# A change to a kernel

A Trainium2 kernel in raw Bass. Each change is traced through the code before it is run; then its result is given, and at the end why.

## The inputs

From the reference program:

~~~python
kernel_name = 'mk_adj_resnorm_d2_adj_r2_a623fd'
_drawn_inputs = setup_inputs
def setup_inputs(seed: int=0):
    np.random.seed(seed)
    _w = jnp.asarray
    def _rec_inputs():
        import jax
        import jax.numpy as jnp
        _gk = jax.random.key(seed)
        x = -0.000929 + 1 * jax.random.normal(jax.random.fold_in(_gk, 1), (8192, 64), jnp.float32)
        _a = jax.random.bernoulli(jax.random.fold_in(_gk, 2), 0.000488281, (8192, 8192))
        _a = jnp.logical_or(_a, jnp.swapaxes(_a, -1, -2))
        _a = jnp.logical_or(_a, jnp.eye(8192, dtype=bool))
        _af = _a.astype(jnp.float32)
        adj = _af
        return (x, adj)
    x, adj = _rec_inputs()
    def _L0_gnn_setup():
        import jax, jax.numpy as jnp
        import numpy as np
        N, D_IN, D_OUT = (8192, 64, 64)
        AVG_DEG = 32.0
        L2_EPS = 1e-12
        key = jax.random.key(seed)
        kx, ka, kw, kb = jax.random.split(key, 4)
        X = jax.random.normal(kx, (N, D_IN), dtype=jnp.float32)
        adj = (jax.random.uniform(ka, (N, N)) < AVG_DEG / N).astype(jnp.float32)
        bound = 1.0 / np.sqrt(2 * D_IN)
        W = jax.random.uniform(kw, (2 * D_IN, D_OUT), dtype=jnp.float32, minval=-bound, maxval=bound)
        b = jax.random.uniform(kb, (D_OUT,), dtype=jnp.float32, minval=-bound, maxval=bound)
        return {'X': X, 'adj': adj, 'W': W, 'b': b}
    _L0_gnn_all = _L0_gnn_setup()
    _L0_gnn_in = {k: v for k, v in _L0_gnn_all.items() if k in ('W', 'b')}
    del _L0_gnn_all
    def _L1_gnn_setup():
        import jax, jax.numpy as jnp
        import numpy as np
        N = 8192
        F = 64
        O = 64
        key = jax.random.key(seed)
        k1, k2, k3 = jax.random.split(key, 3)
        features = jax.random.normal(k1, (N, F), dtype=jnp.float32)
        adj = jax.random.uniform(k2, (N, N), dtype=jnp.float32)
        W = jax.random.normal(k3, (O, 2 * F), dtype=jnp.float32)
        return {'features': features, 'adj': adj, 'W': W}
    _L1_gnn_all = _L1_gnn_setup()
    _L1_gnn_in = {k: v for k, v in _L1_gnn_all.items() if k in ('W',)}
    del _L1_gnn_all
    return {'x': x, 'adj': adj, 'L0_gnn_W': _L0_gnn_in['W'], 'L0_gnn_b': _L0_gnn_in['b'], 'L1_gnn_W': _L1_gnn_in['W']}
def setup_inputs(seed=0):
    import zlib
    import numpy as np
    out = dict(_drawn_inputs(seed))
    spreads = {}
    factors = {'L0_gnn_b': 2.874}
    for name, (base, spread) in spreads.items():
        noise = np.random.default_rng([zlib.crc32(name.encode()), seed]).standard_normal(out[name].shape)
        drawn = base * np.exp(spread * noise) if base else spread * noise
        out[name] = jnp.asarray(drawn.astype(out[name].dtype))
    for name, factor in factors.items():
        out[name] = (out[name] * factor).astype(out[name].dtype)
    return out
~~~

## The kernel

This version passes the check below. Parts that the changes do not touch are left out, as marked.

~~~python
from contextlib import ExitStack
import concourse.bass as bass
from concourse import mybir
F32 = mybir.dt.float32
F16 = mybir.dt.float16
BF16 = mybir.dt.bfloat16
FP8 = mybir.dt.float8e4
U8 = mybir.dt.uint8
U16 = mybir.dt.uint16
U32 = mybir.dt.uint32
I32 = mybir.dt.int32
ALU = mybir.AluOpType
ACT = mybir.ActivationFunctionType
AX_X = mybir.AxisListType.X
N = 8192
F = 64
P = 128
NB = N // P
CH = 2048
NC = N // CH
CB = CH // P
R = 6
BR = 4
NE = NB // BR
START = [0, 12, 20, 28, 36, 44, 52]
LAG = 4
NQ = len(START)
W = 8
HP = 2 * F
XW = HP + 1
GW = HP + XW
PK = P // 8
PKW = PK // 4
TG = 8
NV = NB // TG
VR = 6
LATE = 5
BIT4 = 0x40404040
EPS = 1e-5
YS = 2.0 ** 11
GS = 2.0 ** 7
CS = 2 * YS
YSQ_MAX, YSQ_MIN = 1000.0 * YS * YS, 2.0 ** -14 * YS * YS
W_MAX = 7.9
ROUND = 8388608.0
def low(q):
    return max(0, START[q] - LAG)
def seg(slot):
    return max(q for q in range(NQ) if START[q] <= slot)
def row_seg(n):
    return seg(min(n + 1, NB - 1))
TAIL = low(NQ - 1)
WIDTH = [W] * (NQ - 1) + [NB - TAIL]
ROWS = [START[s + 1] - 1 for s in range(NQ - 1)] + [NB]
BASE = [sum(ROWS[t] * WIDTH[t] * PKW for t in range(s)) for s in range(NQ + 1)]
def piece(slot):
    q = seg(slot)
    end = START[q + 1] if q + 1 < NQ else NB
    j, steps = slot - START[q], end - START[q]
    return j * ROWS[q - 1] // steps, (j + 1) * ROWS[q - 1] // steps
PIECE = max(piece(n)[1] - piece(n)[0] for n in range(START[1], NB))
def turn(slot):
    return slot - START[1]
class Links:
    def __init__(self, eng, sem):
        self.eng, self.sem, self.n = eng, sem, 0
    def __call__(self, ins):
        self.n += 1
        ins.then_inc(self.sem, 1)
        self.eng.wait_ge(self.sem, self.n)
class LoopLinks:
    def __init__(self, eng, sem, settle, base):
        self.eng, self.sem, self.settle, self.base, self.n = eng, sem, settle, base, 0
    def __call__(self, ins):
        self.n += 1
        ins.then_inc(self.sem, 1)
        value = self.base + self.n
        if not isinstance(value, int):
            self.eng.compute_val(value)
            self.settle(self.eng)
        self.eng.wait_ge(self.sem, value)
    def at(self, base):
        self.base, self.n = base, 0
def gnn_kernel(nc, x, adj, w0, b0, w1, out):
    ctx = ExitStack()
    with ctx:
        def sb(name, shape, dt):
            return ctx.enter_context(nc.sbuf_tensor(name, shape, dt))
        def ps(name, shape, dt):
            return ctx.enter_context(nc.psum_tensor(name, shape, dt))
        def sem(name):
            return ctx.enter_context(nc.semaphore(name))
        a_in = sb("a_in", [P, R, CH], F32)
        e8 = sb("e8", [P, NC, CH], FP8)
        pk = sb("pk", [P, 2, NB * PK], U8)
        t_sb = sb("t_sb", [P, 2, NB, P], FP8)
# ... lines 97 to 127 left out
        scratch = store[:, BASE[NQ] - CB * F:BASE[NQ]].bitcast(F32).rearrange("p (b f) -> p b f", f=F)
        v_sb = a_in[:, :, :].rearrange("p c i -> p (c i)").bitcast(FP8).rearrange(
            "p (s b i) -> p s b i", s=VR, i=P)
        o_sb = e8[:, :, :].rearrange("p c i -> p (c i)").bitcast(F32).rearrange("p (s k f) -> p s k f", s=4, f=F)
        sqf = t_sb[:, 0, :, :].rearrange("p b i -> p (b i)").bitcast(F32).rearrange("p (s k f) -> p s k f", s=4, f=F)
        p_ps = ps("p_ps", [P, 2, 512], F32)
# ... lines 134 to 143 left out
        y_ps = [z_ps[:, :, :], u_banks[:, 1, :, :]]
        s_in = [sem(f"s_in{i}") for i in range(R)]
        s_x = [sem(f"s_x{q}") for q in range(NC)]
        s_w = sem("s_w")
# ... lines 148 to 157 left out
        s_ylo = sem("s_ylo")
        s_e = sem("s_e")
        s_half = sem("s_half")
        s_pps = sem("s_pps")
        s_pk = sem("s_pk")
        s_store = sem("s_store")
# ... lines 164 to 197 left out
        def words(ap):
            return ap.rearrange("p b i -> p (b i)").bitcast(U32).rearrange("p (b w) -> p b w", w=P // 4)
        pk_w = pk[:, :, :].rearrange("p s i -> p (s i)").bitcast(U32).rearrange("p (s w) -> p s w", s=2)
        def stored(s, row, rows):
            w = WIDTH[s] * PKW
            return store[:, BASE[s] + row * w:BASE[s] + (row + rows) * w]
        def lows(n):
            return low(row_seg(n))
        def batch_at(n, k):
            if n == BR + 1 + k:
                return 0
            return n // BR - 1 if n % BR == k and n // BR > 1 else None
        def quarters(n, c):
            if n < 2 or n == 2 and c == 0:
                return []
            if n < LATE:
                return [(n - 2, c - 1) if c else (n - 3, 3)]
            if n == LATE and c:
                return [(n - 2, 2 * c - 2), (n - 2, 2 * c - 1)] if c < 3 else [(n - 1, i) for i in range(3)]
            if n == LATE:
                return [(n - 3, 3)]
            return [(n - 1, c - 1) if c else (n - 2, 3)]
        def taken(n):
            if n < 3:
                return []
            return [n - 3] if n <= LATE else [n - 3, n - 2] if n == LATE + 1 else [n - 2]
# ... lines 224 to 234 left out
        GQ = NB // BR
# ... lines 236 to 252 left out
        def count(eng, value):
            if not isinstance(value, int):
                eng.compute_val(value)
            return value
        def settle(eng):
            eng.wait_ge(s_const, 1)
        def if_bad(eng, general):
            eng.wait_ge(s_flag, 1)
            verdict = eng.value_load(bad_i[0:1, 0:1], min_val=0, max_val=P)
            with eng.If(verdict != 0):
                for i in range(4):
                    eng.wait_ge(s_out[i], 16 * NV // 4)
                general()
        block = ctx.enter_context(nc.Block())
        @block.sync
        def _(sp):
            for n in range(NB):
                for c in range(NC):
                    t = n * NC + c
                    if t >= R:
                        sp.wait_ge(s_e, t - R + 1)
                        sp.wait_ge(s_half, t - R + 1)
                    sp.dma_start(a_in[:, t % R, :], adj_v[n, :, c * CH:(c + 1) * CH]).then_inc(s_in[t % R], 16)
            for g in range(NV):
                sp.wait_ge(s_o, g + 1)
# ... lines 278 to 280 left out
            def general_sp():
# ... lines 282 to 285 left out
                for layer in range(2):
                    with sp.Fori(0, NB) as n:
                        for c in range(NC):
                            sp.wait_ge(g_tps, n * GQ + (layer * NB * GQ + 1))
                            sp.dma_start(a_in[:, c, :], adj_v[bass.ds(n, 1), :, c * CH:(c + 1) * CH]
                                         .rearrange("a p c -> (a p) c")).then_inc(g_in[c], 16)
                with sp.Fori(0, NE) as e:
# ... lines 293 to 298 left out
        def _(pe):
            def pack_chunk(n, c):
                pe.wait_ge(s_e, n * NC + c + 1)
                if c % 2 == 0 and n:
                    pe.wait_ge(s_pk, (n - 1) * 2 + c // 2 + 1)
                for b in range(CB):
                    at = ((c % 2) * CB + b) * PK
                    last = nc.tensor.matmul(p_ps[:, c // 2, at:at + PK], e8[:, c, b * P:(b + 1) * P],
                                            pow_bf[:, :], start=True, stop=True)
                last.then_inc(s_pps, 1)
            def sum_quarter(n, i):
                if i == 0:
# ... lines 311 to 315 left out
                for b in range(i * CB, (i + 1) * CB):
                    at = 0 if b < lows(n) else HP
                    last = nc.tensor.matmul(s_ps[:, n % 2, at:GW], t_sb[:, n % 2, b, :], yg[:, b, at:GW],
                                            start=(b == 0), stop=False)
                if i == 3:
                    last = nc.tensor.matmul(s_ps[:, n % 2, HP:GW], id8[:, :], yg[:, n, HP:GW],
                                            start=False, stop=True)
                    last.then_inc(s_sum, 1)
            def catch_up(n, part):
# ... lines 325 to 336 left out
            def transpose_x(g):
                pe.wait_ge(s_x[g * NC // NE], 16)
                if g >= 2:
                    pe.wait_ge((s_xt, s_xtd)[g % 2], g // 2)
                for k in range(BR):
                    last = nc.tensor.transpose(xt_ps[g % 2][0:F, k, :], x_sb[:, g * BR + k, :], ident[:, :])
                last.then_inc(s_xtps, 1)
            def dense_x(g):
                pe.wait_ge((s_xt, s_xtd)[g % 2], g // 2 + 1)
                if g >= 2:
                    pe.wait_ge(s_ylo, g - 1)
                for k in range(BR):
                    last = nc.tensor.matmul(y_ps[g % 2][:, k, :], x_t[:, g % 2, k, :], wy_sb[:, :],
                                            start=True, stop=True)
                last.then_inc(s_yps, 1)
            def dense_products(src, w, bias):
                for k in range(BR):
                    last = nc.tensor.matmul(z_flat[:, k * F:(k + 1) * F], src[:, k, :], w[:, :],
                                            start=True, stop=not bias)
                    if bias:
                        last = nc.tensor.matmul(z_flat[:, k * F:(k + 1) * F], ones_f[0:1, :], b0_sb[0:1, :],
                                                start=False, stop=True)
                return last
            def transpose_h(e):
                pe.wait_ge(s_hn, e + 1)
                if e:
                    pe.wait_ge(s_ht, e)
                for k in range(BR):
                    last = nc.tensor.transpose(c_ps[0:F, k, :], y_sb[:, k, :], ident[:, :])
                last.then_inc(s_htps, 1)
            def dense_h(e):
                pe.wait_ge(s_ht, e + 1)
                if e == 0:
                    pe.wait_ge(s_w2, 1)
                else:
                    pe.wait_ge(s_acc, e)
                for k in range(BR):
                    last = nc.tensor.matmul(z_ps[:, k, :], h_t[:, k, :], w2_sb[:, :], start=True, stop=True)
                last.then_inc(s_gps, 1)
            def tail_sums(j):
                pe.wait_ge(s_v, j + 1)
                if j >= 3:
                    pe.wait_ge(s_vadd, j - 2)
                at = TAIL + (j // NV) * W
                for r in range(TG):
                    for b in range(W):
                        last = nc.tensor.matmul(v_ps[j % 3][:, r, :], v_sb[:, j % VR, r * W + b, :],
                                                yg[:, at + b, 0:HP], start=(b == 0), stop=(b == W - 1))
                last.then_inc(s_vps, 1)
            def general_pe():
                for t in (g_tps, g_use, g_catps):
                    pe.sem_inc(t, 1)
                for layer in range(2):
                    w, bias = ((w0_sb, True), (w1_sb, False))[layer]
                    def transpose_group(n, g):
                        if g % (GQ // NC) == 0:
                            pe.wait_ge(g_in[g * NC // GQ], n * 16 + (layer * NB + 1) * 16)
                        if g >= 2:
                            pe.wait_ge(g_tsb, n * GQ + (layer * NB * GQ + g))
                        for b in range(BR):
                            col = (g * BR + b) * P
                            last = nc.tensor.transpose(tf_ps[g % 2][:, b, :],
                                                       a_in[:, col // CH, col % CH:col % CH + P], ident[:, :])
                        last.then_inc(g_tps, 1)
                    pe.wait_ge(g_ready, layer * NE + 1)
# ... lines 402 to 433 left out
            for n in range(1, NB):
                begins, last_q = n == START[seg(n)], (low(seg(n)) - 1) // CB
                for c in range(NC):
                    pack_chunk(n, c)
                    if n in (1, 2):
                        for g in range(((n - 1) * NC + c) * 2, ((n - 1) * NC + c) * 2 + 2):
# ... lines 440 to 443 left out
                            dense_x(g)
                    if c == 1 and batch_at(n, 3) is not None:
                        transpose_h(batch_at(n, 3))
                    if c == 2 and batch_at(n, 3) is not None:
                        dense_h(batch_at(n, 3))
                    if begins and c == min(last_q, 1) + 1:
                        pe.wait_ge(s_glo, low(seg(n)) // BR)
# ... lines 451 to 479 left out
        def _(act):
# ... lines 481 to 484 left out
            act.dma_start(wy_sb[F:F + 1, 0:F], b0.unsqueeze(0)).then_inc(s_w, 16)
            halves = [a_in[:, i, :].bitcast(U16).rearrange("p (b two) -> p b two", two=2)[:, :, 1]
                      for i in range(R)]
            def sum_codes(n, c):
                t = n * NC + c
                act.wait_ge(s_in[t % R], 16 * (t // R + 1))
                if t >= 2:
                    act.wait_ge(s_half, t - 1)
                nc.scalar.activation(junk[:, t % 2, :], halves[t % R], ACT.Copy, scale=1.0 / 128,
                                     accum_out=half_sum[:, n, c:c + 1]).then_inc(s_half, 1)
            def take_packed(n, h):
                act.wait_ge(s_pps, n * NC + 2 * h + 2)
                if n >= 2:
                    act.wait_ge(s_t, n - 1)
                    act.wait_ge(s_store, n - 1)
                nc.scalar.copy(pk[:, n % 2, h * 512:(h + 1) * 512], p_ps[:, h, :]).then_inc(s_pk, 1)
            def take_sums(n):
                e, k = n // BR, n % BR
                act.wait_ge(s_sum, n + 1)
                if k == 0 and e >= 2:
                    act.wait_ge(s_acc, e - 1)
                    act.wait_ge(s_dcol, e - 1)
                at = 0 if lows(n) else HP
                nc.scalar.copy(agg[:, e % 2, k, at:GW], s_ps[:, n % 2, at:GW]).then_inc(s_agg, 1)
            def take_h(e):
                act.wait_ge(s_htps, e + 1)
                if e:
                    act.wait_ge(s_gps, e)
                nc.scalar.copy(h_t[:, :, :].rearrange("p k i -> p (k i)"),
                               c_ps[0:F, :, :].rearrange("p k i -> p (k i)")).then_inc(s_ht, 1)
            def take_g(e):
                act.wait_ge(s_gps, e + 1)
                nc.scalar.copy(g_hi[:, e * BR:(e + 1) * BR, :], z_ps[:, :, 0:F]).then_inc(s_ghi, 1)
            def take_xt(g):
                act.wait_ge(s_xtps, g + 1)
                if g >= 2:
                    act.wait_ge(s_yps, g - 1)
                else:
                    act.wait_ge(s_wy, 1)
                nc.scalar.copy(x_t[0:F, g % 2, :, :], xt_ps[g % 2][0:F, :, :]).then_inc(s_xt, 1)
            def take_y(g):
                act.wait_ge(s_yps, g + 1)
                nc.scalar.copy(y_hi[:, g * BR:(g + 1) * BR, :], y_ps[g % 2][:, :, F:2 * F]).then_inc(s_yhi, 1)
            def take_xs(part):
                for g in (2 * part, 2 * part + 1):
                    if g == 0:
                        take_xt(0)
                    if g % 2 and g + 1 < NE:
                        take_xt(g + 1)
                    take_y(g)
            def squares(g):
                act.wait_ge(s_vadd, NV + g + 1)
                if g >= 4:
                    act.wait_ge(s_fvar, g - 3)
                nc.scalar.activation(sqf[:, g % 4, :, :], acc[:, g * TG:(g + 1) * TG, :], ACT.Square
                                     ).then_inc(s_sq, 1)
            def finish(g):
                act.wait_ge(s_froot, g + 1)
                if g >= 4:
                    act.wait_ge(s_out[g % 4], 16)
                for k in range(TG):
                    n = g * TG + k
                    last = nc.scalar.activation(o_sb[:, g % 4, k, :], acc[:, n, :], ACT.Copy,
                                                scale=fvar[:, 1, n:n + 1])
                last.then_inc(s_o, 1)
            def general_act():
                act.sem_inc(g_tsb, 1)
                for layer in range(2):
                    with act.Fori(0, NB) as n:
                        for g in range(GQ):
                            act.wait_ge(g_tps, n * GQ + (layer * NB * GQ + g + 2))
                            if g >= 2:
                                act.wait_ge(g_use, n * GQ + (layer * NB * GQ + g))
                            else:
                                act.wait_ge(g_use, n * GQ + (layer * NB * GQ + 1))
                            nc.scalar.copy(g_t[:, g % 2, :, :], tf_ps[g % 2]).then_inc(g_tsb, 1)
                    with act.Fori(0, NE) as e:
                        b = e + layer * NE
                        act.wait_ge(g_catps, b + 2)
                        nc.scalar.copy(cat_t[:, :, :], c_ps[:, :, :]).then_inc(g_catt, 1)
                        act.wait_ge(g_zps, b + 1)
                        nc.scalar.activation(r_sb[:, :, :].rearrange("p k i -> p (k i)"), z_flat[:, 0:BR * F],
                                             ACT.Copy if layer else ACT.Relu).then_inc(g_z, 1)
            for n in range(NB):
                if n == 1:
                    act.wait_ge(s_w1t, 1)
                    nc.scalar.copy(w1_sb[:, :], c_ps[:, 0, 0:F])
                    nc.scalar.copy(w2_sb[:, 0:F], c_ps[0:F, 2, 0:F])
                    nc.scalar.copy(w2_sb[:, F:2 * F], c_ps[0:F, 1, 0:F]).then_inc(s_w1, 1)
                for c in range(NC):
                    sum_codes(n, c)
                    if n in (1, 2):
                        take_xs((n - 1) * NC + c)
                    if c == 0 and n:
                        take_packed(n - 1, 1)
                    if c == 1:
                        for r in taken(n):
                            take_sums(r)
                        if batch_at(n, 3) is not None:
                            take_h(batch_at(n, 3))
                    if c == 2:
                        take_packed(n, 0)
                        if batch_at(n, 3) is not None:
                            take_g(batch_at(n, 3))
            e = NE - 1
            take_packed(NB - 1, 1)
            take_sums(NB - 2)
            take_sums(NB - 1)
            take_h(e)
            take_g(e)
            for g in range(NV + 1):
                if g < NV:
                    squares(g)
                if g:
                    finish(g - 1)
            if_bad(act, general_act)
        @block.vector
        def _(dve):
            link = Links(dve, s_dve)
            bc = lambda t, k: t.unsqueeze(2).to_broadcast([P, k, F])
            dve.wait_ge(s_const, 1)
            link(nc.vector.tensor_copy(pow_f[:, :], ident[:, P - PK:P]))
            for g in range(6, -1, -1):
                link(nc.vector.scalar_tensor_tensor(out=pow_f[:, :], in0=pow_f[:, :], scalar=2.0,
                                                    in1=ident[:, g * PK:(g + 1) * PK], op0=ALU.mult, op1=ALU.add))
            nc.vector.tensor_scalar(id8[:, :], ident[:, :], 2.0, None, ALU.mult, saturate=False)
            nc.vector.tensor_copy(pow_bf[:, :], pow_f[:, :]).then_inc(s_pow, 1)
            link(nc.vector.memset(yg[:, :, 2 * HP:GW], YS))
            link(nc.vector.memset(wy_sb[F:F + 1, F:2 * F], 0.0))
            link(nc.vector.memset(x_t[F:F + 1, :, :, :], 1.0))
            dve.wait_ge(s_w, 80)
            nc.vector.tensor_scalar(wy_sb[0:F, F:2 * F], wy_sb[0:F, F:2 * F], YS, None, ALU.mult).then_inc(s_wy, 1)
            def take_xt(g):
                dve.wait_ge(s_xtps, g + 1)
                if g >= 2:
                    dve.wait_ge(s_yps, g - 1)
                nc.vector.tensor_copy(x_t[0:F, g % 2, :, :], xt_ps[g % 2][0:F, :, :]).then_inc(s_xtd, 1)
            def split_y(part):
                for g in (2 * part, 2 * part + 1):
                    if g % 2 == 0:
                        take_xt(g + 1)
                    rows = slice(g * BR, (g + 1) * BR)
                    dve.wait_ge(s_yhi, g + 1)
                    nc.vector.tensor_copy(acc[:, rows, :], y_ps[g % 2][:, :, 0:F])
                    nc.vector.tensor_tensor(y_lo[:, rows, :], y_ps[g % 2][:, :, F:2 * F], y_hi[:, rows, :],
                                            ALU.subtract).then_inc(s_ylo, 1)
            def guard_y(q):
                cols = slice(q * CB, (q + 1) * CB)
                link(nc.vector.tensor_tensor(scratch, y_hi[:, cols, :], y_hi[:, cols, :], ALU.mult))
                link(nc.vector.tensor_reduce(ysq[:, cols], scratch, AX_X, ALU.add))
            def centre_w(w, rows, one):
                if one:
                    link(nc.vector.tensor_tensor(w[0:F, :], w[0:F, :], ident[0:F, 0:F], ALU.add))
                link(nc.vector.tensor_reduce(small[0:rows, 0, 0:1], w, AX_X, ALU.add))
                link(nc.vector.tensor_scalar(small[0:rows, 0, 0:1], small[0:rows, 0, 0:1], 1.0 / F, None, ALU.mult))
                link(nc.vector.tensor_tensor(w, w, small[0:rows, 0, 0:1].to_broadcast([rows, F]), ALU.subtract))
            def weights():
                dve.wait_ge(s_w1, 1)
                centre_w(w1_sb[:, :], P, True)
                centre_w(w2_sb[:, 0:F], F, False)
                centre_w(w2_sb[:, F:2 * F], F, True)
                link(nc.vector.memset(bad[:, 1:2], 0.0))
                link(nc.vector.tensor_tensor(q_sb[0:F, 0, :], w2_sb[:, 0:F], w2_sb[:, 0:F], ALU.mult))
                link(nc.vector.tensor_reduce(bad[0:F, 1:2], q_sb[0:F, 0, :], AX_X, ALU.max))
                link(nc.vector.tensor_scalar(w2_sb[:, 0:F], w2_sb[:, 0:F], GS, None, ALU.mult))
                nc.vector.tensor_scalar(w2_sb[:, F:2 * F], w2_sb[:, F:2 * F], 2 * GS / CS, None,
                                        ALU.mult).then_inc(s_w2, 1)
            def compare(n, c):
                t = n * NC + c
                dve.wait_ge(s_in[t % R], 16 * (t // R + 1))
                if t >= NC:
                    dve.wait_ge(s_pps, t - NC + 1)
                nc.vector.tensor_scalar(e8[:, c, :], a_in[:, t % R, :], 1.0, None, ALU.is_equal,
                                        saturate=False).then_inc(s_e, 1)
            def unpack_planes(plane, src):
                for g in range(8):
                    op, by = (ALU.logical_shift_left, 6 - g) if g < 7 else (ALU.logical_shift_right, 1)
                    ins = nc.vector.tensor_scalar(plane(g), src, by, BIT4, op, ALU.bitwise_and)
                return ins
            def unpack(n):
                dve.wait_ge(s_pk, n * 2 + 2)
                if n >= 2:
                    dve.wait_ge(s_sum, n - 1)
                dst = words(t_sb[:, n % 2, :, :])
                unpack_planes(lambda g: dst[:, :, g * PKW:(g + 1) * PKW],
                              pk_w[:, n % 2, :].rearrange("p (b w) -> p b w", w=PKW)).then_inc(s_t, 1)
            def unpack_piece(n):
                q, (r0, r1) = seg(n), piece(n)
                dve.wait_ge(s_store, r1)
                if turn(n):
                    dve.wait_ge(s_ups, turn(n))
                dst = words(u_sb[:, 0:(r1 - r0) * W, :])
                unpack_planes(lambda g: dst[:, :, g * PKW:(g + 1) * PKW],
                              stored(q - 1, r0, r1 - r0).rearrange("p (b w) -> p b w", w=PKW)).then_inc(s_u, 1)
            def add_piece(n):
                r0, r1 = piece(n)
                dve.wait_ge(s_ups, turn(n) + 1)
                dve.wait_ge(s_acc, (r1 - 1) // BR + 1)
                if turn(n):
                    dve.wait_ge(s_uadd, turn(n))
                rows = acc[:, r0:r1, :]
                link(nc.vector.tensor_tensor(rows, u_rows[:, 0:r1 - r0, 0:F], rows, ALU.add))
                nc.vector.tensor_tensor(rows, u_rows[:, 0:r1 - r0, F:HP], rows, ALU.add).then_inc(s_uadd, 1)
            def layer1(e):
                rows = slice(e * BR, (e + 1) * BR)
                dve.wait_ge(s_agg, (e + 1) * BR)
                par = e % 2
                link(nc.vector.reciprocal(small[:, 0, :], agg[:, par, :, 2 * HP:GW].rearrange("p k o -> p (k o)")))
                link(nc.vector.tensor_tensor(s_sb[:, :, :], agg[:, par, :, HP:HP + F], agg[:, par, :, HP + F:2 * HP],
                                             ALU.add))
                for k in range(BR):
                    ins = nc.vector.scalar_tensor_tensor(out=r_sb[:, k, :], in0=s_sb[:, k, :],
                                                         scalar=small[:, 0, k:k + 1], in1=acc[:, e * BR + k, :],
                                                         op0=ALU.mult, op1=ALU.add)
                link(ins)
                link(nc.vector.tensor_scalar(r_sb[:, :, :], r_sb[:, :, :], 0.0, None, ALU.max))
                for k in range(BR):
                    ins = nc.vector.scalar_tensor_tensor(out=q_sb[:, k, :], in0=r_sb[:, k, :], scalar=1.0,
                                                         in1=r_sb[:, k, :], op0=ALU.mult, op1=ALU.mult,
                                                         accum_out=small[:, 1, k:k + 1])
                link(ins)
                nc.vector.tensor_scalar(small[:, 1, :], small[:, 1, :], 1e-24, None, ALU.max).then_inc(s_var, 1)
            def residual(e):
                dve.wait_ge(s_root, e * 2 + 1)
                if e:
                    dve.wait_ge(s_htps, e)
                for k in range(BR):
                    ins = nc.vector.scalar_tensor_tensor(out=y_sb[:, k, :], in0=r_sb[:, k, :],
                                                         scalar=small[:, 2, k:k + 1], in1=x_sb[:, e * BR + k, :],
                                                         op0=ALU.mult, op1=ALU.add, accum_out=small[:, 3, k:k + 1])
                link(ins)
                link(nc.vector.tensor_scalar(small[:, 4, :], small[:, 3, :], 1.0 / F, None, ALU.mult))
                for k in range(BR):
                    ins = nc.vector.scalar_tensor_tensor(out=q_sb[:, k, :], in0=y_sb[:, k, :],
                                                         scalar=small[:, 4, k:k + 1], in1=y_sb[:, k, :],
                                                         op0=ALU.subtract, op1=ALU.mult,
                                                         accum_out=small[:, 5, k:k + 1])
                link(ins)
                nc.vector.tensor_scalar(small[:, 5, :], small[:, 5, :], 1.0 / F, EPS, ALU.mult,
                                        ALU.add).then_inc(s_var, 1)
            def normalise(e):
                dve.wait_ge(s_root, e * 2 + 2)
                for k in range(BR):
                    ins = nc.vector.tensor_scalar(y_sb[:, k, :], y_sb[:, k, :], small[:, 4, k:k + 1],
                                                  small[:, 6, k:k + 1], ALU.subtract, ALU.mult)
                ins.then_inc(s_hn, 1)
            def low_part(e):
                rows = slice(e * BR, (e + 1) * BR)
                dve.wait_ge(s_ghi, e + 1)
                nc.vector.tensor_tensor(g_lo[:, rows, :], z_ps[:, :, 0:F], g_hi[:, rows, :],
                                        ALU.subtract).then_inc(s_glo, 1)
            def begin_acc(e):
                par = e % 2
                known = [k for k in range(BR) if lows(e * BR + k)]
                if known:
                    ks = slice(known[0], BR)
                    link(nc.vector.tensor_tensor(s_sb[:, ks, :], agg[:, par, ks, 0:F], agg[:, par, ks, F:HP], ALU.add))
                for k in range(BR):
                    n = e * BR + k
                    if k in known:
                        ins = nc.vector.scalar_tensor_tensor(out=acc[:, n, :], in0=z_ps[:, k, F:2 * F],
                                                             scalar=agg[:, par, k, 2 * HP:GW], in1=s_sb[:, k, :],
                                                             op0=ALU.mult, op1=ALU.add)
                    else:
                        ins = nc.vector.tensor_scalar(acc[:, n, :], z_ps[:, k, F:2 * F], agg[:, par, k, 2 * HP:GW], None,
                                                      ALU.mult)
                ins.then_inc(s_acc, 1)
            def unpack_tail(j):
                g, i = j % NV, j // NV
                if j >= VR:
                    dve.wait_ge(s_vps, j - VR + 1)
                dst = v_sb[:, j % VR, :, :].rearrange("p b i -> p (b i)").bitcast(U32).rearrange(
                    "p (r b w) -> p r b w", r=TG, w=P // 4)
                src = stored(NQ - 1, g * TG, TG).rearrange("p (r b w) -> p r b w", r=TG, w=PKW)
                unpack_planes(lambda t: dst[:, :, :, t * PKW:(t + 1) * PKW],
                              src[:, :, i * W:(i + 1) * W, :]).then_inc(s_v, 1)
            def add_tail(j):
                dve.wait_ge(s_vps, j + 1)
                if j >= NV:
                    dve.wait_ge(s_vadd, j)
                rows = acc[:, (j % NV) * TG:(j % NV + 1) * TG, :]
                link(nc.vector.tensor_tensor(rows, v_ps[j % 3][:, :, 0:F], rows, ALU.add))
                nc.vector.tensor_tensor(rows, v_ps[j % 3][:, :, F:HP], rows, ALU.add).then_inc(s_vadd, 1)
            def variance(g):
                rows = slice(g * TG, (g + 1) * TG)
                dve.wait_ge(s_sq, g + 1)
                link(nc.vector.tensor_reduce(fvar[:, 1, rows], sqf[:, g % 4, :, :], AX_X, ALU.add))
                nc.vector.scalar_tensor_tensor(out=fvar[:, 1, rows], in0=fvar[:, 1, rows], scalar=1.0 / F,
                                               in1=fvar[:, 0, rows], op0=ALU.mult, op1=ALU.add).then_inc(s_fvar, 1)
            def verdict():
                dve.wait_ge(s_half, NB * NC)
                tmp = u_sb[:, :, :].rearrange("p b i -> p (b i)").bitcast(F32)
                r_hs, sums, want = tmp[:, 0:NB * NC], tmp[:, NB * NC:NB * NC + NB], tmp[:, NB * NC + NB:NB * NC + 2 * NB]
                link(nc.vector.tensor_scalar(r_hs, hs_flat, ROUND, None, ALU.add))
                link(nc.vector.tensor_scalar(r_hs, r_hs, ROUND, None, ALU.subtract))
                link(nc.vector.tensor_tensor(r_hs, r_hs, hs_flat, ALU.not_equal))
                link(nc.vector.tensor_reduce(bad[:, 0:1], r_hs, AX_X, ALU.max))
                link(nc.vector.tensor_reduce(sums, half_sum[:, :, :], AX_X, ALU.add))
                link(nc.vector.tensor_scalar(want, dcol[:, :], 1.0 / CS, -1.0, ALU.mult, ALU.add))
                link(nc.vector.scalar_tensor_tensor(out=sums, in0=want, scalar=127.0, in1=sums, op0=ALU.mult,
                                                    op1=ALU.not_equal))
                link(nc.vector.tensor_reduce(bad[:, 2:3], sums, AX_X, ALU.max))
                link(nc.vector.tensor_scalar(sums, ysq[:, :], YSQ_MAX, None, ALU.is_gt))
                link(nc.vector.tensor_scalar(want, ysq[:, :], YSQ_MIN, None, ALU.is_lt))
                link(nc.vector.tensor_tensor(sums, sums, want, ALU.max))
                link(nc.vector.tensor_reduce(bad[:, 3:4], sums, AX_X, ALU.max))
                link(nc.vector.tensor_scalar(bad[:, 1:2], bad[:, 1:2], W_MAX * W_MAX, None, ALU.is_gt))
                link(nc.vector.tensor_reduce(sums[:, 0:1], bad[:, :], AX_X, ALU.max))
                nc.vector.tensor_copy(bad[:, 0:1], sums[:, 0:1]).then_inc(s_bad, 1)
            for n in range(NB):
                compare(n, 0)
                if n in (1, 2):
                    split_y((n - 1) * NC)
                if batch_at(n, 3) is not None:
                    normalise(batch_at(n, 3))
                compare(n, 1)
                if n in (1, 2):
                    split_y((n - 1) * NC + 1)
                if n:
                    unpack(n - 1)
                if n > START[1]:
                    add_piece(n - 1)
                if batch_at(n, 2) is not None:
                    residual(batch_at(n, 2))
                compare(n, 2)
                if n in (1, 2):
                    split_y((n - 1) * NC + 2)
                if n >= START[1]:
                    unpack_piece(n)
                if batch_at(n, 1) is not None:
                    layer1(batch_at(n, 1))
                compare(n, 3)
                if n in (1, 2):
                    split_y((n - 1) * NC + 3)
                if n == 3:
                    weights()
                if 4 <= n < 8:
                    guard_y(n - 4)
                if batch_at(n, 3) is not None:
                    low_part(batch_at(n, 3))
                    begin_acc(batch_at(n, 3))
            e = NE - 1
            unpack(NB - 1)
            add_piece(NB - 1)
            dve.wait_ge(s_half, NB * NC)
            dve.wait_ge(s_e, NB * NC)
            dve.wait_ge(s_store, NB)
            unpack_tail(0)
            unpack_tail(1)
            layer1(e)
            unpack_tail(2)
            residual(e)
            add_tail(0)
            normalise(e)
            unpack_tail(3)
            add_tail(1)
            unpack_tail(4)
            add_tail(2)
            unpack_tail(5)
            low_part(e)
            begin_acc(e)
            add_tail(3)
            unpack_tail(6)
            add_tail(4)
            unpack_tail(7)
            add_tail(5)
            unpack_tail(8)
            add_tail(6)
            unpack_tail(9)
            dve.wait_ge(s_acc, NE)
            dve.wait_ge(s_dcol, NE)
            add_tail(7)
            link(nc.vector.tensor_scalar(fvar[:, 0, :], dcol[:, :], 2 * GS / CS, None, ALU.mult))
            link(nc.vector.scalar_tensor_tensor(out=fvar[:, 0, :], in0=fvar[:, 0, :], scalar=EPS, in1=fvar[:, 0, :],
                                                op0=ALU.mult, op1=ALU.mult))
            unpack_tail(10)
            unpack_tail(11)
            verdict()
            for g in range(NV):
                add_tail(NV + g)
                if g + 12 < 2 * NV:
                    unpack_tail(g + 12)
                if g:
                    variance(g - 1)
            variance(NV - 1)
            dve.wait_ge(s_badps, 1)
            nc.vector.tensor_copy(bad_i[0:1, 0:1], c_ps[0:1, 0, 0:1]).then_inc(s_flag, 1)
            def general_dve():
                MEAN1, FINISH1, FINISH2 = 5, 9, 5
                gl = LoopLinks(dve, s_dve, settle, link.n)
                gb = link.n
                sm = g_small
                def mean1_steps(total, deg, rows, scale):
                    gl(nc.vector.tensor_scalar(degp1[:, bass.ds(rows, BR)], deg, scale, 1.0, ALU.mult, ALU.add))
                    gl(nc.vector.reciprocal(rdeg2[:, bass.ds(rows, BR)], degp1[:, bass.ds(rows, BR)]))
                    gl(nc.vector.tensor_scalar(sm[:, 1, :], degp1[:, bass.ds(rows, BR)], 1.0, None, ALU.max))
                    gl(nc.vector.reciprocal(sm[:, 2, :], sm[:, 1, :]))
                    gl(nc.vector.scalar_tensor_tensor(out=nsum[:, :, :], in0=total, scalar=scale,
                                                      in1=cat[:, :, 0:F], op0=ALU.mult, op1=ALU.add))
                    return nc.vector.tensor_tensor(cat[:, :, F:2 * F], nsum[:, :, :], bc(sm[:, 2, :], BR), ALU.mult)
                def centre(src):
                    gl(nc.vector.tensor_reduce(sm[:, 5, :], src, AX_X, ALU.add))
                    gl(nc.vector.tensor_scalar(sm[:, 5, :], sm[:, 5, :], 1.0 / F, None, ALU.mult))
                    gl(nc.vector.tensor_tensor(y_sb[:, :, :], src, bc(sm[:, 5, :], BR), ALU.subtract))
                def variances(y):
                    gl(nc.vector.tensor_tensor(q_sb[:, :, :], y, y, ALU.mult))
                    gl(nc.vector.tensor_reduce(sm[:, 6, :], q_sb[:, :, :], AX_X, ALU.add))
                    nc.vector.tensor_scalar(sm[:, 6, :], sm[:, 6, :], 1.0 / F, EPS, ALU.mult,
                                            ALU.add).then_inc(g_var, 1)
                dve.sem_inc(g_took, 1)
                dve.wait_ge(g_x, 16 * NC + 16)
                nc.vector.memset(g_feat[:, :, F:F + 1], 1.0).then_inc(g_ready, 1)
                for layer in range(2):
                    with dve.Fori(0, NB) as n:
                        this = count(dve, (n + (layer * NB + 1)) * GQ + 1)
                        settle(dve)
                        dve.wait_ge(g_use, this)
                        nc.vector.tensor_copy(g_agg[:, bass.ds(n, 1), :].rearrange("p a f -> p (a f)"),
                                              s_ps[:, 0, 0:F + 1]).then_inc(g_took, 1)
                    dve.wait_ge(g_took, (layer + 1) * NB + 1)
                    with dve.Fori(0, NE) as e:
                        b = e + layer * NE
                        per = MEAN1 + FINISH1 if layer == 0 else FINISH2
                        gl.at(e * (per + 1) + gb)
                        total = g_agg[:, bass.ds(e * BR, BR), 0:F]
                        deg = g_agg[:, bass.ds(e * BR, BR), F:F + 1].rearrange("p k o -> p (k o)")
                        feat = g_feat[:, bass.ds(e * BR, BR), 0:F]
                        old = count(dve, b + 1)
                        settle(dve)
                        dve.wait_ge(g_catps, old)
                        gl(nc.vector.tensor_copy(cat[:, :, 0:F], feat))
                        if layer == 0:
                            mean1_steps(total, deg, e * BR, 1.0).then_inc(g_cat, 1)
                        else:
                            nc.vector.tensor_tensor(cat[:, :, F:2 * F], total,
                                                    bc(rdeg2[:, bass.ds(e * BR, BR)], BR),
                                                    ALU.mult).then_inc(g_cat, 1)
                        dve.wait_ge(g_z, b + 1)
                        if layer == 0:
                            gl(nc.vector.tensor_tensor(q_sb[:, :, :], r_sb[:, :, :], r_sb[:, :, :], ALU.mult))
                            gl(nc.vector.tensor_reduce(sm[:, 3, :], q_sb[:, :, :], AX_X, ALU.add))
                            nc.vector.tensor_scalar(sm[:, 3, :], sm[:, 3, :], 1e-24, None, ALU.max).then_inc(g_var, 1)
                            dve.wait_ge(g_root, e * 2 + 1)
                            gl(nc.vector.tensor_tensor(y_sb[:, :, :], r_sb[:, :, :], bc(sm[:, 4, :], BR), ALU.mult))
                            gl(nc.vector.tensor_tensor(r_sb[:, :, :], y_sb[:, :, :], cat[:, :, 0:F], ALU.add))
                            centre(r_sb[:, :, :])
                            variances(y_sb[:, :, :])
                            this = count(dve, e * 2 + 2)
                            settle(dve)
                            dve.wait_ge(g_root, this)
                            nc.vector.tensor_tensor(feat, y_sb[:, :, :], bc(sm[:, 7, :], BR),
                                                    ALU.mult).then_inc(g_ready, 1)
                        else:
                            dve.wait_ge(g_out, e * 16 + 16)
                            centre(r_sb[:, :, :])
                            variances(y_sb[:, :, :])
                            dve.wait_ge(g_root, e + (2 * NE + 1))
                            nc.vector.tensor_tensor(o_sb[:, 0, 0:BR, :], y_sb[:, :, :], bc(sm[:, 7, :], BR),
                                                    ALU.mult).then_inc(g_o, 1)
                        assert gl.n == per + 1, gl.n
                    gb += NE * (per + 1)
            if_bad(dve, general_dve)
        @block.gpsimd
        def _(pool):
            link = Links(pool, s_pool)
            link(nc.gpsimd.memset(ident[:, :], 0.0))
            nc.gpsimd.memset(ones_f[:, :], 1.0)
            link(nc.gpsimd.memset(minus_half[:, :], -0.5))
            nc.gpsimd.affine_select(out=ident[:, :], in_=ident[:, :], compare_op=ALU.not_equal, fill=1.0,
                                    base=0, pattern=[[-1, P]], channel_multiplier=1).then_inc(s_const, 1)
            for q in range(NC):
                pool.dma_start(x_sb[:, q * CB:(q + 1) * CB, :], x_v[:, q * CB:(q + 1) * CB, :]).then_inc(s_x[q], 16)
            def root(i, e):
                pool.wait_ge(s_var, e * 2 + i + 1)
                src, dst = ((1, 2), (5, 6))[i]
                nc.gpsimd.tensor_tensor(small[:, dst, :], small[:, src, :], minus_half[:, 0:BR],
                                        ALU.pow).then_inc(s_root, 1)
            def degrees(e):
                pool.wait_ge(s_agg, (e + 1) * BR)
                nc.gpsimd.tensor_copy(dcol[:, e * BR:(e + 1) * BR],
                                      agg[:, e % 2, :, 2 * HP:GW].rearrange("p k o -> p (k o)")).then_inc(s_dcol, 1)
            def keep(n):
                pool.wait_ge(s_pk, n * 2 + 2)
                for s in range(row_seg(n), NQ):
                    at = low(s) * PKW
                    ins = nc.gpsimd.tensor_copy(stored(s, n, 1), pk_w[:, n % 2, at:at + WIDTH[s] * PKW])
                ins.then_inc(s_store, 1)
            def final_root(g):
                pool.wait_ge(s_fvar, g + 1)
                rows = slice(g * TG, (g + 1) * TG)
                nc.gpsimd.tensor_tensor(fvar[:, 1, rows], fvar[:, 1, rows], minus_half[:, :],
                                        ALU.pow).then_inc(s_froot, 1)
            def general_pool():
                def g_root_step(i, value):
                    pool.wait_ge(g_var, value)
                    src, dst = ((3, 4), (6, 7))[i]
                    nc.gpsimd.tensor_tensor(g_small[:, dst, :], g_small[:, src, :], minus_half[:, 0:BR],
                                            ALU.pow).then_inc(g_root, 1)
                with pool.Fori(0, NE) as e:
                    g_root_step(0, e * 2 + 1)
                    g_root_step(1, e * 2 + 2)
                with pool.Fori(0, NE) as e:
                    g_root_step(1, e + (2 * NE + 1))
            for n in range(1, NB):
                if batch_at(n, 1) is not None:
                    degrees(batch_at(n, 1))
                keep(n - 1)
                if batch_at(n, 1) is not None:
                    root(0, batch_at(n, 1))
                if batch_at(n, 2) is not None:
                    root(1, batch_at(n, 2))
            keep(NB - 1)
            degrees(NE - 1)
# ... lines 998 to 1002 left out
def kernel(**inputs):
# ... lines 1004 to 1006 left out
    from concourse.bass_utils import run_bass_kernel_spmd as _run
    nc = _bacc.Bacc("TRN2", target_bir_lowering=False, num_devices=1)
    arrays, args = {}, []
    for name in ("x", "adj", "L0_gnn_W", "L0_gnn_b", "L1_gnn_W"):
        a = _np.ascontiguousarray(inputs[name])
        arrays[f"in_{name}"] = a
        args.append(nc.dram_tensor(f"in_{name}", a.shape, _mybir.dt.from_np(a.dtype), kind="ExternalInput").ap())
    res = nc.dram_tensor("out_h", (N, F), _mybir.dt.float32, kind="ExternalOutput").ap()
# ... lines 1015 to 1018 left out
~~~

## The check

Each version is built for the chip and then run in the instruction-level simulator with its race detector on. The run must end, and the outputs must be finite and agree with the reference within bounds. A version can fail by a data race, a semaphore race, a deadlock, NaN or inf, wrong values, a read of memory that it has not written, or a refusal by the build. The simulator fills memory that was never written with NaN and refuses most reads of bytes that still belong to an earlier tile.

## Change 1, to the kernel above

~~~diff
--- before.py
+++ after.py
@@ -649,13 +649,14 @@
                 link(nc.vector.tensor_scalar(w2_sb[:, 0:F], w2_sb[:, 0:F], GS, None, ALU.mult))
                 nc.vector.tensor_scalar(w2_sb[:, F:2 * F], w2_sb[:, F:2 * F], 2 * GS / CS, None,
                                         ALU.mult).then_inc(s_w2, 1)
-            def compare(n, c):
-                t = n * NC + c
-                dve.wait_ge(s_in[t % R], 16 * (t // R + 1))
+            def compare(n, h):
+                t = n * NC + 2 * h
+                for i in (t, t + 1):
+                    dve.wait_ge(s_in[i % R], 16 * (i // R + 1))
                 if t >= NC:
-                    dve.wait_ge(s_pps, t - NC + 1)
-                nc.vector.tensor_scalar(e8[:, c, :], a_in[:, t % R, :], 1.0, None, ALU.is_equal,
-                                        saturate=False).then_inc(s_e, 1)
+                    dve.wait_ge(s_pps, t + 2 - NC)
+                nc.vector.tensor_scalar(e8[:, 2 * h:2 * h + 2, :], a_in[:, t % R:t % R + 2, :], 1.0, None,
+                                        ALU.is_equal, saturate=False).then_inc(s_e, 2)
             def unpack_planes(plane, src):
                 for g in range(8):
                     op, by = (ALU.logical_shift_left, 6 - g) if g < 7 else (ALU.logical_shift_right, 1)
@@ -792,12 +793,11 @@
                 link(nc.vector.tensor_reduce(sums[:, 0:1], bad[:, :], AX_X, ALU.max))
                 nc.vector.tensor_copy(bad[:, 0:1], sums[:, 0:1]).then_inc(s_bad, 1)
             for n in range(NB):
-                compare(n, 0)
                 if n in (1, 2):
                     split_y((n - 1) * NC)
                 if batch_at(n, 3) is not None:
                     normalise(batch_at(n, 3))
-                compare(n, 1)
+                compare(n, 0)
                 if n in (1, 2):
                     split_y((n - 1) * NC + 1)
                 if n:
@@ -806,14 +806,13 @@
                     add_piece(n - 1)
                 if batch_at(n, 2) is not None:
                     residual(batch_at(n, 2))
-                compare(n, 2)
                 if n in (1, 2):
                     split_y((n - 1) * NC + 2)
                 if n >= START[1]:
                     unpack_piece(n)
                 if batch_at(n, 1) is not None:
                     layer1(batch_at(n, 1))
-                compare(n, 3)
+                compare(n, 1)
                 if n in (1, 2):
                     split_y((n - 1) * NC + 3)
                 if n == 3:
~~~

### Trace

**Step 1. The hunks, in order.**
- Hunk 1: `compare(n, h)` handles two chunks. It waits on two `s_in` semaphores and on `s_pps` at `t + 2 - NC`. It reads `a_in[:, t % R:t % R + 2, :]`, writes `e8[:, 2h:2h+2, :]` and adds 2 to `s_e`.
- Hunk 2: the first compare of a slot moves below `split_y((n-1)*NC)` and `normalise`, to where the second one stood.
- Hunk 3: the old `compare(n, 2)` goes. The second pair is compared where the old `compare(n, 3)` stood, below `split_y(.. + 2)`, `unpack_piece` and `layer1`.

**Step 2. Shapes and slots.** `t = 4n + 2h` is always even and `R = 6`, so `t % R` is 0, 2 or 4 and the slice ends at 2, 4 or 6. It never leaves `a_in`. For n=0, h=1, t=2 gives slots 2:4. For n=1, h=0, t=4 gives 4:6. For n=1, h=1, t=6 gives 0:2. For the last call, t=254 gives 254 % 6 = 2, slots 2:4. Source and destination are both `[128, 2, 2048]`, both in SBUF, both starting at partition 0. The FP8 output of a Vector compare is unchanged in kind. Nothing is out of bounds.

**Step 3. Do the input waits cover both chunks?** `for i in (t, t + 1): dve.wait_ge(s_in[i % R], 16 * (i // R + 1))`. At t=4 the waits are `s_in[4] >= 16` and `s_in[5] >= 16`. At t=6 they are `s_in[0] >= 32` and `s_in[1] >= 32`. Each slot has its own semaphore, and a refill waits on `s_e` and `s_half`, so the full 16 belongs to one load. Both chunks have landed before the read.

**Step 4. Is `e8` free when it is overwritten?** At t=4 the wait is `s_pps >= 2`, meaning `pack_chunk(0,0)` and `pack_chunk(0,1)` are done. These are the readers of e8 chunks 0 and 1, exactly those written. At t=6 the wait is `s_pps >= 4`, covering chunks 2 and 3. At t=254 it is 252, covering every chunk through 251, the old holders of e8 2 and 3. The write-after-read order holds.

**Step 5. The counts of `s_e`.** After `compare(n,0)` the value is 4n+2, and after `compare(n,1)` it is 4n+4. `pack_chunk(n,c)` waits for `4n+c+1`, so chunk 0 is released together with chunk 1, once both are written. The final `dve.wait_ge(s_e, NB * NC)` is 256 = 64·4. The loader waits `t - R + 1`. For chunk 7 it needs `s_e >= 2`, which the first call supplies, and for chunk 9 it needs 4, after slot 0. The loader can always supply the pair that the next compare wants. The Trainium skill gives compute semaphore increments as 1. It states no refusal of 2 on a compute instruction, so a small doubt about the builder stays open.

**Step 6. Does moving the first compare below `split_y` close a cycle?** Slot 0 runs neither `split_y` nor `normalise`, so `compare(0,0)` and `compare(0,1)` bring `s_e` to 4. The Vector queue then enters n=1, and its first work is `split_y(0)`. With part=0 and g=0, it calls `take_xt(1)`, which waits `s_xtps >= 2`, then reaches `dve.wait_ge(s_yhi, g + 1)`, that is `s_yhi >= 1`.

**Step 7. Who raises `s_yhi` to 1?** Only `take_y(0)` on ScalarE, which first waits `act.wait_ge(s_yps, g + 1)`, that is `s_yps >= 1`. `s_yps` is raised by `last.then_inc(s_yps, 1)` in `dense_x(g)`. The printed PE loop is `for n in range(1, NB)`, `for c in range(NC)`, `pack_chunk(n, c)`, then `if n in (1, 2): for g in range(((n - 1) * NC + c) * 2, ...)` with `dense_x(g)`. For n=1, c=0 the range is g = 0, 1. So `dense_x(0)` comes after `pack_chunk(1, 0)` on the PE queue. Lines 402 to 433 and 440 to 443 are left out. The range already starts at g=0, however, and the waits `g + 1` count one `dense_x` for each g.

**Step 8. What does `pack_chunk(1, 0)` wait for?** `pe.wait_ge(s_e, n * NC + c + 1)` is `s_e >= 5`. The value is 4. The next increment comes from `compare(1, 0)`, which in the changed order stands behind `split_y(0)` on the Vector queue. A wait blocks everything behind it in its engine's instruction stream. The PE reorder window pulls only LDWEIGHTS ahead of in-flight matmuls, and never passes a matmul across an unmet semaphore wait. The cycle is therefore:
- Vector at `s_yhi >= 1` needs ScalarE's `take_y(0)`.
- ScalarE at `s_yps >= 1` needs PE's `dense_x(0)`.
- PE at `s_e >= 5` needs Vector's `compare(1, 0)`.

In the old order `compare(1, 0)` came first and raised `s_e` to 5 before `split_y(0)`. If the Vector queue should stop even earlier, at `s_xtps >= 2`, `compare(1, 0)` is still unreached.

**Step 9. The other moved place.** `split_y(2)` at n=1 stands before `compare(1, 1)`. It covers g = 4, 5 and needs `s_yhi >= 5`, hence `dense_x(4)`, which follows `pack_chunk(1, 2)` with `s_e >= 7`. After `compare(1, 0)` the count would be 6, and 7 comes only with `compare(1, 1)`. This is a second cycle of the same form. By contrast, `split_y(1)` follows `compare(1, 0)` and needs `dense_x(2)` and `dense_x(3)` behind `pack_chunk(1, 1)`, `s_e >= 6`, which is met.

**Step 10. Later slots, briefly.** `layer1(1)` at n=9 waits `s_agg >= 8`. Row 7 is taken by ScalarE at c=1, and its last quarter (7, 3) belongs to `quarters(9, 0)`. That needs no chunk beyond the first pair of slot 9, for which `compare(9, 0)` gives `s_e = 38`. `unpack(n-1)` needs `take_packed(n-1, 1)`, which ScalarE issues at c=0. `normalise` needs only Pool's second root for the batch, fed by the previous slot's `residual`. The call sites of `catch_up`, which feed `add_piece`, are left out and not judged.

**Step 11. Weighing.** Slices, data waits and reuse waits are sound, so a race is not the expected end. The cycle in slot 1 does not depend on timing: three in-order streams each wait for an increment that stands behind another's wait. It is met before any output is written, and slot 1 would lock again at its third quarter. The forecast is a deadlock with `s_e` standing at 4.

Verdict before the run: it deadlocks (chance of passing: 2 in 100).

### Result

The version deadlocked.

~~~text
DeadlockException: Deadlock detected!
simulate(): machine quiescent with 22 timeline(s) still parked — deadlock:
  core 0 I-1016: parked on SemWait { wait: SyncWait { sync_type: semaphore, id: 122, ant_name: Some("s_e"), wait_mode: sem_ge_imm, wait_value: Some(5), wait_reg: None }, receive_overhead_ns: 12 }
  core 0 I-13258: parked on SemWait { wait: SyncWait { sync_type: semaphore, id: 117, ant_name: Some("s_xtps"), wait_mode: sem_ge_imm, wait_value: Some(1), wait_reg: None }, receive_overhead_ns: 4 }
  core 0 I-15165: parked on SemWait { wait: SyncWait { sync_type: semaphore, id: 117, ant_name: Some("s_xtps"), wait_mode: sem_ge_imm, wait_value: Some(2), wait_reg: None }, receive_overhead_ns: 7 }
  core 0 I-18561: parked on SemWait { wait: SyncWait { sync_type: semaphore, id: 125, ant_name: Some("s_pk"), wait_mode: sem_ge_imm, wait_value: Some(2), wait_reg: None }, receive_overhead_ns: 35 }
[cut]
~~~

## Trying a fix

Step 8 found this cycle. PE is the stream parked on `s_e` 5; `s_xtps` 1 is ScalarE's `take_xt(0)` and 2 is Vector's `take_xt(1)`; `s_pk` 2 is Pool's `keep(0)`. The message is cut. Step 9 needs the second pair moved too.

~~~diff
--- before.py
+++ after.py
@@ -794,9 +794,9 @@
                 nc.vector.tensor_copy(bad[:, 0:1], sums[:, 0:1]).then_inc(s_bad, 1)
             for n in range(NB):
+                compare(n, 0)
                 if n in (1, 2):
                     split_y((n - 1) * NC)
                 if batch_at(n, 3) is not None:
                     normalise(batch_at(n, 3))
-                compare(n, 0)
                 if n in (1, 2):
                     split_y((n - 1) * NC + 1)
@@ -807,4 +807,5 @@
                 if batch_at(n, 2) is not None:
                     residual(batch_at(n, 2))
+                compare(n, 1)
                 if n in (1, 2):
                     split_y((n - 1) * NC + 2)
@@ -813,5 +814,4 @@
                 if batch_at(n, 1) is not None:
                     layer1(batch_at(n, 1))
-                compare(n, 1)
                 if n in (1, 2):
                     split_y((n - 1) * NC + 3)
~~~

`compare(1, 0)` now raises `s_e` to 6 before `split_y(0)`, and `compare(1, 1)` raises it to 8 before `split_y(2)`. At every point `s_e` is at least what the original order gave. The new risk is that each pair waits one chunk earlier, on `s_pps` 4n-2 and 4n; both counts belong to PE's slot n-1, whose printed waits need nothing from Vector's slot n. Left-out lines keep a small doubt. Chance of passing: 92 in 100.

The patched version passed the check.

The pass confirms that the reordered pairs cure the deadlock in the simulator; the patched version was not run on a chip. Both pair compares and the `s_e` increments of 2 stay. Given up are the later places below `normalise`, `unpack_piece` and `layer1`, in every slot although the cycles lie in slots 1 and 2. No run tested either move alone, so the need for the second is not proven by a run.

## Why change 1 failed

The rule comes from the code: a wait blocks what follows on its engine, and each awaited increment stands behind another wait. In the original kernel `compare(n, 0)` and `compare(n, 2)` stood ahead of the `split_y` calls that need their chunks. A chip would hang as well, since the debugging page of the Trainium skill names unsatisfiable semaphore waits as a cause (not run).

The trace in hindsight. Steps 6 to 8 decided it: the moved `split_y(0)` and the count of `s_e`.

Step 8 names the wrong wait in two of its three links. "Vector at `s_yhi >= 1`" should be `s_xtps >= 2`, and "ScalarE at `s_yps >= 1`" should be `s_xtps >= 1`. Step 6's "then reaches `dve.wait_ge(s_yhi, g + 1)`" is likewise not reached. Step 8 did allow for Vector's earlier stop, and the PE link holds, and with it a cycle of Vector and PE.

The call site of `transpose_x` is left out; the message shows only that no group had been transposed when PE parked. The second cycle in step 9 was not run alone; the patched version lacks it. Step 5's doubt about adding 2 to `s_e` is settled for the build and simulator, because the patched version keeps it.

To carry over. When a produce step is moved later on an in-order engine, check every blocking call that now precedes it: its awaited increment must not stand, directly or through a chain of waits on other engines, behind a wait for that same produce step.
